# A change to a kernel

A Trainium2 kernel in Tile for eight cores. Each change is traced through the code before it is run; then its result is given, and at the end why.

## The inputs

From the reference program:

~~~python
kernel_name = 'mk_xattn_ffn_d1_seqx_r4_57e658'
~~~

The reference program's inputs, by name, type and shape, before any split over the cores:

~~~text
x: bfloat16 [4, 512, 256]
ctx_1024: bfloat16 [4, 1601, 256]
L0_xattn_Wq: bfloat16 [256, 256]
L0_xattn_bq: bfloat16 [256]
L0_xattn_Wk: bfloat16 [256, 256]
L0_xattn_bk: bfloat16 [256]
L0_xattn_Wv: bfloat16 [256, 256]
L0_xattn_bv: bfloat16 [256]
L0_xattn_Wo: bfloat16 [256, 256]
L0_xattn_bo: bfloat16 [256]
L0_ffn_gate_w: bfloat16 [8, 256]
L0_ffn_w_up: bfloat16 [8, 768, 256]
L0_ffn_w_down: bfloat16 [8, 256, 384]
L0_ffn_sg_gate: bfloat16 [384, 256]
L0_ffn_sg_up: bfloat16 [384, 256]
L0_ffn_sg_down: bfloat16 [256, 384]
~~~

## The kernel

This version passes the check below.

~~~python
from concourse import bass, mybir
from concourse.masks import make_identity
F32 = mybir.dt.float32
BF = mybir.dt.bfloat16
I32 = mybir.dt.int32
ACTF = mybir.ActivationFunctionType
ALU = mybir.AluOpType
def input_shard_spec():
    b = ("core_a", "core_b")
    return {"x": (b, None, None), "ctx_1024": (b, None, None)}
def kernel(tc, ins, outs):
    nc = tc.nc
    out = outs[0]
    x_d = ins["x"]
    ctx_d = ins["ctx_1024"]
    import contextlib
    with contextlib.ExitStack() as st:
        cst = st.enter_context(tc.sbuf_pool(name="cst", bufs=1))
        wk = st.enter_context(tc.sbuf_pool(name="wk", bufs=2))
        hp = st.enter_context(tc.sbuf_pool(name="hp", bufs=3))
        ps = st.enter_context(tc.psum_pool(name="ps", bufs=3))
        po = st.enter_context(tc.psum_pool(name="po", bufs=1))
        ET = mybir.EngineType
        startup = contextlib.ExitStack()
        startup.enter_context(tc.manual_schedule(engines={ET.Pool, ET.PE, ET.DVE, ET.Activation}))
        warm = cst.tile([128, 512], BF, name="warm")
        nc.vector.memset(warm[:], 0.0)
        par_v = nc.vector.snap(nc.vector.partition_id() & 1)
        par_p = nc.gpsimd.snap(nc.gpsimd.partition_id() & 1)
        xa = cst.tile([128, 2, 2, 256], BF, name="xa")
        nc.sync.dma_start(out=xa[:], in_=x_d[0].rearrange("(t p two) d -> p t two d", t=2, p=128, two=2))
        ctxT = cst.tile([128, 2, 512], BF, name="ctxT")
        wnat = {}
        def load_w(n, eng):
            t = cst.tile([128, 2, 256], BF, name="nat" + n)
            eng.dma_start(out=t[:], in_=ins["L0_xattn_" + n].rearrange("(c p) d -> p c d", p=128))
            wnat[n] = t
        load_w("Wk", nc.sync)
        load_w("Wv", nc.scalar)
        load_w("Wq", nc.sync)
        nc.sync.dma_start_transpose(out=ctxT[:], in_=ctx_d[0, 0:512, :])
        bqkv = cst.tile([128, 3, 2], BF, name="bqkv")
        for i, n in enumerate(("bk", "bq", "bv")):
            nc.scalar.dma_start(out=bqkv[:, i, :], in_=ins["L0_xattn_" + n].rearrange("(c p) -> p c", p=128))
        bo_bc = cst.tile([128, 256], BF, name="bo_bc")
        gate_n = cst.tile([8, 256], BF, name="gate_n")
        load_w("Wo", nc.sync)
        nc.sync.dma_start(out=bo_bc[:], in_=ins["L0_xattn_bo"][None, :].to_broadcast([128, 256]))
        nc.sync.dma_start(out=gate_n[:], in_=ins["L0_ffn_gate_w"][:, :])
        ident = cst.tile([128, 128], BF, name="ident")
        make_identity(nc, ident[:])
        mhalf = cst.tile([128, 2], F32, name="mhalf")
        nc.gpsimd.memset(mhalf[:], -0.5)
        hm = cst.tile([128, 8], F32, name="hm")
        nc.gpsimd.memset(hm[:], 1.0)
        nc.gpsimd.affine_select(out=hm[:], in_=hm[:], compare_op=ALU.is_ge, fill=0.0, base=0,
                                pattern=[[-16, 8]], channel_multiplier=1)
        nc.gpsimd.affine_select(out=hm[:], in_=hm[:], compare_op=ALU.is_ge, fill=0.0, base=15,
                                pattern=[[16, 8]], channel_multiplier=-1)
        M01 = cst.tile([128, 2, 64], BF, name="M01")
        nc.gpsimd.memset(M01[:], 1.0)
        nc.gpsimd.affine_select(out=M01[:], in_=M01[:], compare_op=ALU.is_ge, fill=0.0, base=0,
                                pattern=[[1, 2], [2, 64]], channel_multiplier=-1)
        PT = [cst.tile([128, 16, 256], BF, name="PT0"), cst.tile([128, 16, 512], BF, name="PT1")]
        V1 = cst.tile([128, 4, 16, 17], BF, name="V1")
        nc.vector.memset(V1[:, :, :, 16:17], 1.0)
        wg, wu, wd = [], [], []
        guT = cst.tile([128, 2, 384], BF, name="sgT")
        uuT = cst.tile([128, 2, 384], BF, name="suT")
        ddT = cst.tile([128, 3, 256], BF, name="sdT")
        nc.sync.dma_start_transpose(out=guT[:], in_=ins["L0_ffn_sg_gate"][:, :])
        nc.sync.dma_start_transpose(out=uuT[:], in_=ins["L0_ffn_sg_up"][:, :])
        nc.sync.dma_start_transpose(out=ddT[:], in_=ins["L0_ffn_sg_down"][:, :])
        wg.append(guT[:, :, :]); wu.append(uuT[:, :, :]); wd.append(ddT[:, :, :])
        upv = ins["L0_ffn_w_up"].rearrange("e r d -> (e r) d")
        dnv = ins["L0_ffn_w_down"].rearrange("e r d -> (e r) d")
        for e in range(0, 8, 2):
            upT = cst.tile([128, 2, 1536], BF, name=f"upT{e}")
            dnT = cst.tile([128, 3, 512], BF, name=f"dnT{e}")
            nc.sync.dma_start_transpose(out=upT[:], in_=upv[e * 768:(e + 2) * 768, :])
            nc.sync.dma_start_transpose(out=dnT[:], in_=dnv[e * 256:(e + 2) * 256, :])
            for k in range(2):
                wg.append(upT[:, :, k * 768:k * 768 + 384])
                wu.append(upT[:, :, k * 768 + 384:k * 768 + 768])
                wd.append(dnT[:, :, k * 256:(k + 1) * 256])
        def layernorm(srcs, dsts, tag, between=None):
            n = len(srcs)
            mv = wk.tile([128, n, 2], F32, name="mv", tag="mv" + tag)
            for i in range(n):
                stt = wk.tile([128, 6], F32, name="st", tag=f"st{tag}{i}")
                nc.vector.bn_stats(out=stt[:], in_=srcs[i])
                nc.vector.bn_aggr(out=mv[:, i, :], in_=stt[:])
            ve = wk.tile([128, n], F32, name="ve", tag="ve" + tag)
            nc.vector.tensor_scalar(out=ve[:], in0=mv[:, :, 1], scalar1=1e-5, scalar2=None, op0=ALU.add)
            rstd = wk.tile([128, n], F32, name="rstd", tag="rs" + tag)
            nc.gpsimd.tensor_tensor(out=rstd[:], in0=ve[:], in1=mhalf[:, 0:n], op=ALU.pow)
            if between is not None:
                between()
            for i in range(n):
                nc.vector.tensor_scalar(out=dsts[i], in0=srcs[i], scalar1=mv[:, i, 0:1], scalar2=rstd[:, i:i + 1],
                                        op0=ALU.subtract, op1=ALU.mult)
        pw = po.tile([128, 512], F32, name="pw", tag="oy")
        def fill(n):
            for _ in range(n):
                nc.tensor.matmul(pw[:], warm[:, 0:128], warm[:], start=True, stop=True)
        WT = {}
        def wtrans(n, eng):
            p = ps.tile([128, 2, 256], BF, name="ptr", tag="s")
            for c in range(2):
                for o in range(2):
                    nc.tensor.transpose(p[:, c, o * 128:(o + 1) * 128], wnat[n][:, o, c * 128:(c + 1) * 128], ident[:])
            t = cst.tile([128, 2, 256], BF, name="T" + n)
            if eng is nc.scalar:
                nc.scalar.copy(out=t[:], in_=p[:])
            else:
                nc.vector.tensor_copy(out=t[:], in_=p[:])
            WT[n] = t
        KT = cst.tile([128, 2, 512], BF, name="KT")
        QTs = cst.tile([128, 2, 256], BF, name="QTs")
        QTm = cst.tile([128, 2, 8, 256], BF, name="QTm")
        b32 = cst.tile([128, 2, 2], F32, name="b32")
        def kproj(o):
            p = ps.tile([128, 512], F32, name="pk", tag="s")
            for c in range(2):
                nc.tensor.matmul(p[:], WT["Wk"][:, c, o * 128:(o + 1) * 128], ctxT[:, c, :], start=c == 0, stop=c == 1)
            nc.scalar.activation(out=KT[:, o, :], in_=p[:], func=ACTF.Identity, bias=b32[:, 0, o:o + 1])
        def vproj(kt2):
            p = ps.tile([128, 2, 256], F32, name="pv", tag="s")
            for k in range(2):
                kt = kt2 * 2 + k
                for c in range(2):
                    nc.tensor.matmul(p[:, k, :], ctxT[:, c, kt * 128:(kt + 1) * 128], WT["Wv"][:, c, :], start=c == 0, stop=c == 1)
            nc.scalar.copy(out=V1[:, 2 * kt2:2 * kt2 + 2, :, 0:16], in_=p[:].rearrange("p k (h d) -> p k h d", h=16))
        fill(8)
        nc.scalar.activation(out=warm[:, 0:1], in_=mhalf[:, 0:1], func=ACTF.Exp)
        M = cst.tile([128, 64], BF, name="M")
        nc.vector.tensor_copy(out=M[:], in_=M01[:, bass.ds(par_v, 1), :])
        xn = cst.tile([128, 2, 256], BF, name="xn")
        xsel = [xa[:, t, bass.ds(par_v, 1), :] for t in range(2)]
        def between():
            wtrans("Wk", nc.vector)
            wtrans("Wq", nc.scalar)
            wtrans("Wv", nc.scalar)
            nc.vector.tensor_copy(out=b32[:], in_=bqkv[:, 0:2, :])
        layernorm([v[:, 0, :] for v in xsel], [xn[:, t, :] for t in range(2)], "a", between)
        fill(2)
        kproj(0)
        nc.gpsimd.memset(PT[0][:, :, 0:64], 0.0)
        p = ps.tile([128, 2, 256], BF, name="pxt", tag="s")
        for t in range(2):
            for c in range(2):
                nc.tensor.transpose(p[:, c, t * 128:(t + 1) * 128], xn[:, t, c * 128:(c + 1) * 128], ident[:])
        xnT = cst.tile([128, 2, 256], BF, name="xnT")
        nc.vector.tensor_copy(out=xnT[:], in_=p[:])
        kproj(1)
        pq = ps.tile([128, 2, 256], F32, name="pq", tag="s")
        for o in range(2):
            for c in range(2):
                nc.tensor.matmul(pq[:, o, :], WT["Wq"][:, c, o * 128:(o + 1) * 128], xnT[:, c, :], start=c == 0, stop=c == 1)
        vproj(0)
        vproj(1)
        def qs(o):
            nc.vector.tensor_scalar(out=QTs[:, o, :], in0=pq[:, o, :], scalar1=b32[:, 1, o:o + 1], scalar2=0.25,
                                    op0=ALU.add, op1=ALU.mult)
        def qm(o, m0):
            for m in range(m0, m0 + 4):
                nc.vector.tensor_scalar(out=QTm[:, o, m, :], in0=QTs[:, o, :], scalar1=hm[:, m:m + 1], scalar2=None, op0=ALU.mult)
        bvT = cst.tile([128, 2, 128], BF, name="bvT")
        nc.gpsimd.tensor_copy(out=bvT[:], in_=bqkv[:, 2, :].unsqueeze(2).to_broadcast([128, 2, 128]))
        nc.gpsimd.memset(PT[1][:, :, 0:64], 0.0)
        xb = cst.tile([128, 2, 256], F32, name="xb")
        for t in range(2):
            nc.gpsimd.tensor_tensor(out=xb[:, t, :], in0=xa[:, t, bass.ds(par_p, 1), :][:, 0, :], in1=bo_bc[:], op=ALU.add)
        o_ps = [None, None]
        s_t = {}
        def korder(t):
            return [1, 0] if t == 0 else [3, 2, 0, 1]
        def heads(t, i):
            return slice(4 * i, 4 * i + 4) if t == 0 else slice(2 * i, 2 * i + 2)
        def scores(t, i):
            s = ps.tile([128, 2, 512], F32, name="s", tag="s")
            s_t[t, i] = s
            for n, kt in enumerate(korder(t)):
                lo = 64 if n == 0 else 0
                c0, c1 = max(0, 128 * n - 64), 128 * n + 64
                for g in range(2):
                    h = (4 * i + 2 * g) if t == 0 else 2 * i + g
                    c, m = h // 8, h % 8
                    lhs = KT[:, c, kt * 128:(kt + 1) * 128]
                    if t == 0:
                        nc.tensor.matmul(s[:, g, 0:384].rearrange("p (h q) -> p h q", h=2)[:, :, c0:c1], lhs,
                                         QTm[:, c, m:m + 2, lo:128], start=True, stop=True)
                    else:
                        nc.tensor.matmul(s[:, g, c0:c1], lhs, QTm[:, c, m, 128 + lo:256], start=True, stop=True)
        def soft(t, i):
            s = s_t.pop((t, i))
            P = PT[t][:, heads(t, i), :]
            if t == 0:
                nc.scalar.activation(out=P[:, :, 64:256].rearrange("p (g h) q -> p g h q", g=2),
                                     in_=s[:, :, 0:384].rearrange("p g (h q) -> p g h q", h=2), func=ACTF.Exp)
            else:
                nc.scalar.activation(out=P[:, :, 64:512], in_=s[:, :, 0:448], func=ACTF.Exp)
            D = P[:, :, 64:192].rearrange("p h (b q) -> p h b q", b=2)
            nc.vector.tensor_tensor(out=D, in0=D, in1=M[:, None, None, :].to_broadcast([128, 4 - 2 * t, 2, 64]), op=ALU.mult)
        def pv(t, i):
            ko = korder(t)
            for h in range(16)[heads(t, i)]:
                for n, kt in enumerate(ko):
                    nc.tensor.matmul(o_ps[t][:, h, :], PT[t][:, h, 128 * n:128 * n + 128], V1[:, kt, h, :],
                                     start=n == 0, stop=n == len(ko) - 1)
        x1 = [None, None]
        xT = [None, None]
        xh = [None, None]
        xs = [None, None]
        gT = cst.tile([128, 2, 8], BF, name="gT")
        def gate_trans():
            p = po.tile([128, 2, 8], BF, name="pg", tag="m")
            for c in range(2):
                nc.tensor.transpose(p[:, c, :], gate_n[:, c * 128:(c + 1) * 128], ident[0:8, 0:8])
            nc.vector.tensor_copy(out=gT[:], in_=p[:])
        def post(t):
            o = o_ps[t]
            r = wk.tile([128, 16], F32, name="r", tag=f"r{t}")
            nc.vector.reciprocal(out=r[:], in_=o[:, :, 16])
            On = wk.tile([128, 16, 16], BF, name="On", tag=f"On{t}")
            nc.vector.tensor_tensor(out=On[:], in0=o[:, :, 0:16], in1=r[:].unsqueeze(2).to_broadcast([128, 16, 16]), op=ALU.mult)
            yield
            p = po.tile([128, 2, 128], BF, name="pOT", tag="m")
            Of = On[:].rearrange("p h d -> p (h d)")
            for c in range(2):
                nc.tensor.transpose(p[:, c, :], Of[:, c * 128:(c + 1) * 128], ident[:])
            OT = wk.tile([128, 2, 128], BF, name="OT", tag=f"OT{t}")
            nc.vector.tensor_copy(out=OT[:], in_=p[:])
            yield
            p = po.tile([128, 256], F32, name="pwo", tag="m")
            for c in range(2):
                nc.tensor.matmul(p[:], bvT[:, c, :], WT["Wo"][:, c, :], start=c == 0, stop=False)
            for c in range(2):
                nc.tensor.matmul(p[:], OT[:, c, :], WT["Wo"][:, c, :], start=False, stop=c == 1)
            x1[t] = cst.tile([128, 256], F32, name=f"x1_{t}")
            nc.vector.tensor_tensor(out=x1[t][:], in0=p[:], in1=xb[:, t, :], op=ALU.add)
            x2 = cst.tile([128, 256], BF, name=f"x2_{t}")
            layernorm([x1[t][:]], [x2[:]], f"b{t}")
            yield
            yield
            p = po.tile([128, 2, 128], BF, name="px2", tag="m")
            for c in range(2):
                nc.tensor.transpose(p[:, c, :], x2[:, c * 128:(c + 1) * 128], ident[:])
            xT[t] = cst.tile([128, 2, 128], BF, name=f"xT{t}")
            xh[t] = cst.tile([128, 2, 128], BF, name=f"xh{t}")
            nc.vector.tensor_copy(out=xT[t][:], in_=p[:])
            nc.vector.tensor_scalar(out=xh[t][:], in0=xT[t][:], scalar1=0.5, scalar2=None, op0=ALU.mult)
            yield
            p = po.tile([128, 8], F32, name="plg", tag="m")
            for c in range(2):
                nc.tensor.matmul(p[:], xT[t][:, c, :], gT[:, c, :], start=c == 0, stop=c == 1)
            lg = wk.tile([128, 8], F32, name="lg", tag=f"lg{t}")
            nc.vector.tensor_copy(out=lg[:], in_=p[:])
            mx = wk.tile([128, 8], F32, name="mx", tag=f"mx{t}")
            nc.vector.max(out=mx[:], in_=lg[:])
            nm = wk.tile([128, 1], F32, name="nm", tag=f"nm{t}")
            nc.vector.tensor_scalar(out=nm[:], in0=mx[:, 0:1], scalar1=-1.0, scalar2=None, op0=ALU.mult)
            ex = wk.tile([128, 8], F32, name="ex", tag=f"ex{t}")
            nc.scalar.activation(out=ex[:], in_=lg[:], func=ACTF.Exp, bias=nm[:])
            em = wk.tile([128, 8], F32, name="em", tag=f"em{t}")
            sm = wk.tile([128, 1], F32, name="sm", tag=f"sm{t}")
            nc.vector.scalar_tensor_tensor(out=em[:], in0=lg[:], scalar=mx[:, 1:2], in1=ex[:], op0=ALU.is_ge, op1=ALU.mult,
                                           accum_out=sm[:])
            rs = wk.tile([128, 1], F32, name="rsm", tag=f"rsm{t}")
            nc.vector.reciprocal(out=rs[:], in_=sm[:])
            comb = wk.tile([128, 8], BF, name="comb", tag=f"cb{t}")
            nc.vector.tensor_scalar(out=comb[:], in0=em[:], scalar1=rs[:], scalar2=0.5, op0=ALU.mult, op1=ALU.mult)
            D = wk.tile([128, 8, 128], BF, name="D", tag=f"D{t}")
            xs[t] = cst.tile([128, 2, 8, 128], BF, name=f"xs{t}")
            for q in range(2):
                nc.vector.tensor_tensor(out=D[:, 4 * q:4 * q + 4, :], in0=ident[:, None, :].to_broadcast([128, 4, 128]),
                                        in1=comb[:, 4 * q:4 * q + 4].unsqueeze(2).to_broadcast([128, 4, 128]), op=ALU.mult)
            yield
            for q in range(2):
                p = ps.tile([128, 2, 512], F32, name="pxs", tag="s")
                for c in range(2):
                    nc.tensor.matmul(p[:, c, :], x2[:, c * 128:(c + 1) * 128],
                                     D[:, 4 * q:4 * q + 4, :].rearrange("p e q -> p (e q)"), start=True, stop=True)
                for c in range(2):
                    ov = xs[t][:, c, 4 * q:4 * q + 4, :].rearrange("p e q -> p (e q)")
                    if c == t:
                        nc.vector.tensor_copy(out=ov, in_=p[:, c, :])
                    else:
                        nc.scalar.copy(out=ov, in_=p[:, c, :])
                yield
        y_all = cst.tile([128, 2, 256], BF, name="y_all")
        y_ps = [None, None]
        h_t = {}
        def gu(t, e):
            s = ps.tile([128, 2, 512], F32, name="gu", tag="s")
            for b, (w, rhs) in enumerate(((wg[e], xT[t][:]), (wu[e], xh[t][:] if e == 0 else xs[t][:, :, e - 1, :]))):
                for h in range(3):
                    for c in range(2):
                        nc.tensor.matmul(s[:, b, h * 128:(h + 1) * 128], w[:, c, h * 128:(h + 1) * 128], rhs[:, c, :],
                                         start=c == 0, stop=c == 1)
            th = hp.tile([128, 384], BF, name="th", tag="th")
            nc.scalar.activation(out=th[:], in_=s[:, 0, 0:384], func=ACTF.Tanh, scale=0.5)
            a = hp.tile([128, 384], BF, name="a", tag="a")
            nc.vector.scalar_tensor_tensor(out=a[:], in0=th[:], scalar=1.0, in1=s[:, 0, 0:384], op0=ALU.add, op1=ALU.mult)
            hh = hp.tile([128, 384], BF, name="hh", tag="hh")
            ub = hp.tile([128, 384], BF, name="ub", tag="ub")
            nc.scalar.copy(out=ub[:], in_=s[:, 1, 0:384])
            nc.vector.tensor_tensor(out=hh[:], in0=a[:], in1=ub[:], op=ALU.mult)
            h_t[t, e] = hh
        def down(t, e):
            if e == 0:
                y_ps[t] = po.tile([128, 256], F32, name="y", tag="oy")
            hh = h_t.pop((t, e))
            for h in range(3):
                nc.tensor.matmul(y_ps[t][:], hh[:, h * 128:(h + 1) * 128], wd[e][:, h, :],
                                 start=e == 0 and h == 0, stop=e == 8 and h == 2)
            if e == 8:
                nc.vector.tensor_tensor(out=y_all[:, t, :], in0=y_ps[t][:], in1=x1[t][:], op=ALU.add)
        def step(g):
            if g is not None:
                next(g, None)
        steps = [(0, i) for i in range(4)] + [(1, i) for i in range(8)]
        N = len(steps)
        posts = [None, None]
        qs(0)
        qm(0, 0)
        scores(0, 0)
        qm(0, 4)
        qs(1)
        scores(0, 1)
        qm(1, 0)
        startup.close()
        st.enter_context(tc.manual_schedule(engines={ET.Pool}))
        o_ps[0] = po.tile([128, 16, 17], F32, name="o0", tag="oy")
        for n, (t, i) in enumerate(steps):
            soft(t, i)
            if n == 0:
                qm(1, 4)
            if n + 2 < N:
                scores(*steps[n + 2])
            if n == 3:
                wtrans("Wo", nc.vector)
                gate_trans()
            if t == 1:
                step(posts[0])
            if (t, i) == (1, 0):
                o_ps[1] = po.tile([128, 16, 17], F32, name="o1", tag="oy")
            pv(t, i)
            if (t, i) == (0, 3):
                posts[0] = post(0)
                step(posts[0])
        for _ in posts[0]:
            pass
        posts[1] = post(1)
        units = [(t, e) for t in range(2) for e in range(9)]
        gu(*units[0])
        step(posts[1])
        gu(*units[1])
        for n in range(len(units)):
            if n + 2 < len(units):
                gu(*units[n + 2])
            down(*units[n])
            if n < 8:
                step(posts[1])
        every = cst.tile([128, 8, 512], BF, name="every")
        with tc.collective(replica_groups=[list(range(8))], shared_outs=[every[:]], sems=1) as cc:
            (recv,) = cc.sems
            inc = cc.remote_dma_broadcast_einops(every[:], y_all[:].rearrange("p t d -> p (t d)"), remote_sem=recv,
                                                 repeat="R p f -> S p R f")
            cc.wait_inc(recv, inc, acquire=[every[:]])
        for r in range(8):
            ov = out[r // 2].rearrange("(t p two) d -> two p t d", t=2, p=128, two=2)
            nc.sync.dma_start(out=ov[r % 2], in_=every[:, r, :].rearrange("p (t d) -> p t d", t=2))
~~~

## The check

Each version is built for the chip and then run in the instruction-level simulator with its race detector on. The run must end, and the outputs must be finite and agree with the reference within bounds. A version can fail by a data race, a semaphore race, a deadlock, NaN or inf, wrong values, a read of memory that it has not written, or a refusal by the build. The simulator fills memory that was never written with NaN and refuses most reads of bytes that still belong to an earlier tile. Tile gives a tile its slot at its first write; tiles of one tag take their slots in the order in which the code first writes them, while other ready work may be reordered; a deadlock over slots is found when the kernel is built. The race detector takes semaphore waits and drains, with what follows from them, as order. Queue order serves between TensorE's matmuls and transposes, except in the row-tile case below; on another engine it does not order a compute instruction's write after an earlier compute instruction's read, whatever the distance. It also counts as data races, when nothing orders them, two engines on one PSUM bank and 32-partition quadrant, reads included; two matmuls from different row tiles of one tiling mode into one bank and quadrant; and two Pool instructions in which different Q7 cores both read or both write the same 16 partitions, the cores being counted from each operand's start partition. A wait on an engine's compute instruction covers its earlier compute instructions. Most reads of SBUF or PSUM bytes last written under another tensor's name are refused, padding included.

## Change 1, to the kernel above

~~~diff
--- before.py
+++ after.py
@@ -36,17 +36,20 @@
             eng.dma_start(out=t[:], in_=ins["L0_xattn_" + n].rearrange("(c p) d -> p c d", p=128))
             wnat[n] = t
         load_w("Wk", nc.sync)
-        load_w("Wv", nc.scalar)
         load_w("Wq", nc.sync)
         nc.sync.dma_start_transpose(out=ctxT[:], in_=ctx_d[0, 0:512, :])
+        load_w("Wv", nc.sync)
         bqkv = cst.tile([128, 3, 2], BF, name="bqkv")
         for i, n in enumerate(("bk", "bq", "bv")):
-            nc.scalar.dma_start(out=bqkv[:, i, :], in_=ins["L0_xattn_" + n].rearrange("(c p) -> p c", p=128))
+            nc.sync.dma_start(out=bqkv[:, i, :], in_=ins["L0_xattn_" + n].rearrange("(c p) -> p c", p=128))
         bo_bc = cst.tile([128, 256], BF, name="bo_bc")
         gate_n = cst.tile([8, 256], BF, name="gate_n")
         load_w("Wo", nc.sync)
         nc.sync.dma_start(out=bo_bc[:], in_=ins["L0_xattn_bo"][None, :].to_broadcast([128, 256]))
         nc.sync.dma_start(out=gate_n[:], in_=ins["L0_ffn_gate_w"][:, :])
+        acw = cst.tile([128, 1], F32, name="acw")
+        nc.vector.memset(acw[:], 0.0)
+        nc.scalar.activation(out=acw[:], in_=acw[:], func=ACTF.Exp)
         ident = cst.tile([128, 128], BF, name="ident")
         make_identity(nc, ident[:])
         mhalf = cst.tile([128, 2], F32, name="mhalf")
@@ -83,22 +86,21 @@
                 wg.append(upT[:, :, k * 768:k * 768 + 384])
                 wu.append(upT[:, :, k * 768 + 384:k * 768 + 768])
                 wd.append(dnT[:, :, k * 256:(k + 1) * 256])
-        def layernorm(srcs, dsts, tag, between=None):
+        def layernorm(srcs, dsts, tag):
             n = len(srcs)
             mv = wk.tile([128, n, 2], F32, name="mv", tag="mv" + tag)
+            st6 = wk.tile([128, n, 6], F32, name="st", tag="st" + tag)
             for i in range(n):
-                stt = wk.tile([128, 6], F32, name="st", tag=f"st{tag}{i}")
-                nc.vector.bn_stats(out=stt[:], in_=srcs[i])
-                nc.vector.bn_aggr(out=mv[:, i, :], in_=stt[:])
-            ve = wk.tile([128, n], F32, name="ve", tag="ve" + tag)
-            nc.vector.tensor_scalar(out=ve[:], in0=mv[:, :, 1], scalar1=1e-5, scalar2=None, op0=ALU.add)
+                nc.vector.bn_stats(out=st6[:, i, :], in_=srcs[i])
+            for i in range(n):
+                nc.vector.bn_aggr(out=mv[:, i, :], in_=st6[:, i, :])
             rstd = wk.tile([128, n], F32, name="rstd", tag="rs" + tag)
-            nc.gpsimd.tensor_tensor(out=rstd[:], in0=ve[:], in1=mhalf[:, 0:n], op=ALU.pow)
-            if between is not None:
-                between()
-            for i in range(n):
-                nc.vector.tensor_scalar(out=dsts[i], in0=srcs[i], scalar1=mv[:, i, 0:1], scalar2=rstd[:, i:i + 1],
-                                        op0=ALU.subtract, op1=ALU.mult)
+            nc.gpsimd.tensor_scalar(out=rstd[:], in0=mv[:, :, 1], scalar1=1e-5, scalar2=-0.5, op0=ALU.add, op1=ALU.pow)
+            def finish():
+                for i in range(n):
+                    nc.vector.tensor_scalar(out=dsts[i], in0=srcs[i], scalar1=mv[:, i, 0:1], scalar2=rstd[:, i:i + 1],
+                                            op0=ALU.subtract, op1=ALU.mult)
+            return finish
         pw = po.tile([128, 512], F32, name="pw", tag="oy")
         def fill(n):
             for _ in range(n):
@@ -131,19 +133,17 @@
                 for c in range(2):
                     nc.tensor.matmul(p[:, k, :], ctxT[:, c, kt * 128:(kt + 1) * 128], WT["Wv"][:, c, :], start=c == 0, stop=c == 1)
             nc.scalar.copy(out=V1[:, 2 * kt2:2 * kt2 + 2, :, 0:16], in_=p[:].rearrange("p k (h d) -> p k h d", h=16))
-        fill(8)
-        nc.scalar.activation(out=warm[:, 0:1], in_=mhalf[:, 0:1], func=ACTF.Exp)
+        fill(5)
         M = cst.tile([128, 64], BF, name="M")
         nc.vector.tensor_copy(out=M[:], in_=M01[:, bass.ds(par_v, 1), :])
         xn = cst.tile([128, 2, 256], BF, name="xn")
         xsel = [xa[:, t, bass.ds(par_v, 1), :] for t in range(2)]
-        def between():
-            wtrans("Wk", nc.vector)
-            wtrans("Wq", nc.scalar)
-            wtrans("Wv", nc.scalar)
-            nc.vector.tensor_copy(out=b32[:], in_=bqkv[:, 0:2, :])
-        layernorm([v[:, 0, :] for v in xsel], [xn[:, t, :] for t in range(2)], "a", between)
-        fill(2)
+        fin = layernorm([v[:, 0, :] for v in xsel], [xn[:, t, :] for t in range(2)], "a")
+        wtrans("Wk", nc.vector)
+        wtrans("Wq", nc.scalar)
+        fill(1)
+        fin()
+        nc.vector.tensor_copy(out=b32[:], in_=bqkv[:, 0:2, :])
         kproj(0)
         nc.gpsimd.memset(PT[0][:, :, 0:64], 0.0)
         p = ps.tile([128, 2, 256], BF, name="pxt", tag="s")
@@ -152,13 +152,11 @@
                 nc.tensor.transpose(p[:, c, t * 128:(t + 1) * 128], xn[:, t, c * 128:(c + 1) * 128], ident[:])
         xnT = cst.tile([128, 2, 256], BF, name="xnT")
         nc.vector.tensor_copy(out=xnT[:], in_=p[:])
-        kproj(1)
+        wtrans("Wv", nc.scalar)
         pq = ps.tile([128, 2, 256], F32, name="pq", tag="s")
         for o in range(2):
             for c in range(2):
                 nc.tensor.matmul(pq[:, o, :], WT["Wq"][:, c, o * 128:(o + 1) * 128], xnT[:, c, :], start=c == 0, stop=c == 1)
-        vproj(0)
-        vproj(1)
         def qs(o):
             nc.vector.tensor_scalar(out=QTs[:, o, :], in0=pq[:, o, :], scalar1=b32[:, 1, o:o + 1], scalar2=0.25,
                                     op0=ALU.add, op1=ALU.mult)
@@ -217,21 +215,21 @@
             p = po.tile([128, 2, 8], BF, name="pg", tag="m")
             for c in range(2):
                 nc.tensor.transpose(p[:, c, :], gate_n[:, c * 128:(c + 1) * 128], ident[0:8, 0:8])
-            nc.vector.tensor_copy(out=gT[:], in_=p[:])
+            nc.vector.tensor_scalar(out=gT[:], in0=p[:], scalar1=-1.0, scalar2=None, op0=ALU.mult)
         def post(t):
             o = o_ps[t]
             r = wk.tile([128, 16], F32, name="r", tag=f"r{t}")
             nc.vector.reciprocal(out=r[:], in_=o[:, :, 16])
             On = wk.tile([128, 16, 16], BF, name="On", tag=f"On{t}")
             nc.vector.tensor_tensor(out=On[:], in0=o[:, :, 0:16], in1=r[:].unsqueeze(2).to_broadcast([128, 16, 16]), op=ALU.mult)
-            yield
+            yield "On"
             p = po.tile([128, 2, 128], BF, name="pOT", tag="m")
             Of = On[:].rearrange("p h d -> p (h d)")
             for c in range(2):
                 nc.tensor.transpose(p[:, c, :], Of[:, c * 128:(c + 1) * 128], ident[:])
             OT = wk.tile([128, 2, 128], BF, name="OT", tag=f"OT{t}")
             nc.vector.tensor_copy(out=OT[:], in_=p[:])
-            yield
+            yield "OT"
             p = po.tile([128, 256], F32, name="pwo", tag="m")
             for c in range(2):
                 nc.tensor.matmul(p[:], bvT[:, c, :], WT["Wo"][:, c, :], start=c == 0, stop=False)
@@ -239,10 +237,12 @@
                 nc.tensor.matmul(p[:], OT[:, c, :], WT["Wo"][:, c, :], start=False, stop=c == 1)
             x1[t] = cst.tile([128, 256], F32, name=f"x1_{t}")
             nc.vector.tensor_tensor(out=x1[t][:], in0=p[:], in1=xb[:, t, :], op=ALU.add)
+            yield "x1"
             x2 = cst.tile([128, 256], BF, name=f"x2_{t}")
-            layernorm([x1[t][:]], [x2[:]], f"b{t}")
-            yield
-            yield
+            fin = layernorm([x1[t][:]], [x2[:]], f"b{t}")
+            yield "stats"
+            fin()
+            yield "x2"
             p = po.tile([128, 2, 128], BF, name="px2", tag="m")
             for c in range(2):
                 nc.tensor.transpose(p[:, c, :], x2[:, c * 128:(c + 1) * 128], ident[:])
@@ -250,33 +250,30 @@
             xh[t] = cst.tile([128, 2, 128], BF, name=f"xh{t}")
             nc.vector.tensor_copy(out=xT[t][:], in_=p[:])
             nc.vector.tensor_scalar(out=xh[t][:], in0=xT[t][:], scalar1=0.5, scalar2=None, op0=ALU.mult)
-            yield
+            yield "xT"
             p = po.tile([128, 8], F32, name="plg", tag="m")
             for c in range(2):
                 nc.tensor.matmul(p[:], xT[t][:, c, :], gT[:, c, :], start=c == 0, stop=c == 1)
-            lg = wk.tile([128, 8], F32, name="lg", tag=f"lg{t}")
-            nc.vector.tensor_copy(out=lg[:], in_=p[:])
             mx = wk.tile([128, 8], F32, name="mx", tag=f"mx{t}")
-            nc.vector.max(out=mx[:], in_=lg[:])
-            nm = wk.tile([128, 1], F32, name="nm", tag=f"nm{t}")
-            nc.vector.tensor_scalar(out=nm[:], in0=mx[:, 0:1], scalar1=-1.0, scalar2=None, op0=ALU.mult)
+            nc.vector.max(out=mx[:], in_=p[:])
             ex = wk.tile([128, 8], F32, name="ex", tag=f"ex{t}")
-            nc.scalar.activation(out=ex[:], in_=lg[:], func=ACTF.Exp, bias=nm[:])
+            nc.scalar.activation(out=ex[:], in_=p[:], func=ACTF.Exp, bias=mx[:, 7:8], scale=-1.0)
+            yield "gate"
             em = wk.tile([128, 8], F32, name="em", tag=f"em{t}")
             sm = wk.tile([128, 1], F32, name="sm", tag=f"sm{t}")
-            nc.vector.scalar_tensor_tensor(out=em[:], in0=lg[:], scalar=mx[:, 1:2], in1=ex[:], op0=ALU.is_ge, op1=ALU.mult,
+            nc.vector.scalar_tensor_tensor(out=em[:], in0=p[:], scalar=mx[:, 6:7], in1=ex[:], op0=ALU.is_le, op1=ALU.mult,
                                            accum_out=sm[:])
             rs = wk.tile([128, 1], F32, name="rsm", tag=f"rsm{t}")
             nc.vector.reciprocal(out=rs[:], in_=sm[:])
-            comb = wk.tile([128, 8], BF, name="comb", tag=f"cb{t}")
+            comb = wk.tile([128, 8], F32, name="comb", tag=f"cb{t}")
             nc.vector.tensor_scalar(out=comb[:], in0=em[:], scalar1=rs[:], scalar2=0.5, op0=ALU.mult, op1=ALU.mult)
+            yield "comb"
             D = wk.tile([128, 8, 128], BF, name="D", tag=f"D{t}")
             xs[t] = cst.tile([128, 2, 8, 128], BF, name=f"xs{t}")
             for q in range(2):
-                nc.vector.tensor_tensor(out=D[:, 4 * q:4 * q + 4, :], in0=ident[:, None, :].to_broadcast([128, 4, 128]),
-                                        in1=comb[:, 4 * q:4 * q + 4].unsqueeze(2).to_broadcast([128, 4, 128]), op=ALU.mult)
-            yield
-            for q in range(2):
+                for e in range(4 * q, 4 * q + 4):
+                    nc.vector.tensor_scalar(out=D[:, e, :], in0=ident[:], scalar1=comb[:, e:e + 1], scalar2=None, op0=ALU.mult)
+                yield "D"
                 p = ps.tile([128, 2, 512], F32, name="pxs", tag="s")
                 for c in range(2):
                     nc.tensor.matmul(p[:, c, :], x2[:, c * 128:(c + 1) * 128],
@@ -287,7 +284,7 @@
                         nc.vector.tensor_copy(out=ov, in_=p[:, c, :])
                     else:
                         nc.scalar.copy(out=ov, in_=p[:, c, :])
-                yield
+                yield "xs"
         y_all = cst.tile([128, 2, 256], BF, name="y_all")
         y_ps = [None, None]
         h_t = {}
@@ -323,14 +320,14 @@
         N = len(steps)
         posts = [None, None]
         qs(0)
+        kproj(1)
         qm(0, 0)
         scores(0, 0)
         qm(0, 4)
+        vproj(0)
         qs(1)
         scores(0, 1)
         qm(1, 0)
-        startup.close()
-        st.enter_context(tc.manual_schedule(engines={ET.Pool}))
         o_ps[0] = po.tile([128, 16, 17], F32, name="o0", tag="oy")
         for n, (t, i) in enumerate(steps):
             soft(t, i)
@@ -338,30 +335,39 @@
                 qm(1, 4)
             if n + 2 < N:
                 scores(*steps[n + 2])
-            if n == 3:
+            if n == 1:
+                vproj(1)
+            if n == 2:
                 wtrans("Wo", nc.vector)
                 gate_trans()
-            if t == 1:
+            if t == 1 and i > 0:
                 step(posts[0])
+                if i in (3, 5):
+                    step(posts[0])
             if (t, i) == (1, 0):
                 o_ps[1] = po.tile([128, 16, 17], F32, name="o1", tag="oy")
             pv(t, i)
             if (t, i) == (0, 3):
                 posts[0] = post(0)
                 step(posts[0])
+        posts[1] = post(1)
+        units = [(t, e) for t in range(2) for e in range(9)]
+        step(posts[0])
+        gu(*units[0])
+        step(posts[0])
+        step(posts[1])
         for _ in posts[0]:
             pass
-        posts[1] = post(1)
-        units = [(t, e) for t in range(2) for e in range(9)]
-        gu(*units[0])
-        step(posts[1])
         gu(*units[1])
         for n in range(len(units)):
             if n + 2 < len(units):
                 gu(*units[n + 2])
+            if n < 9:
+                step(posts[1])
             down(*units[n])
-            if n < 8:
+            if n in (3, 5):
                 step(posts[1])
+        startup.close()
         every = cst.tile([128, 8, 512], BF, name="every")
         with tc.collective(replica_groups=[list(range(8))], shared_outs=[every[:]], sems=1) as cc:
             (recv,) = cc.sems
~~~

### Trace

1. Hunks in order.
   - Loads: `Wv` and the three `bqkv` rows move from the scalar queue to sync. A new [128,1] F32 tile `acw` takes a memset and an in-place Exp.
   - `layernorm`: one `st6` tile replaces the two `stt` tiles. `ve` goes, and Pool does add and pow in one `tensor_scalar`. The normalising loop is returned as `finish`.
   - Startup: `fill(5)` and `fill(1)`; `between` is unrolled; `wtrans("Wv")`, `kproj(1)` and both `vproj` move.
   - `gate_trans` negates `gT`. `post` gains yields, reads its logits from PSUM, makes `comb` F32 and builds D by `tensor_scalar`.
   - Main loop: step counts change, and `vproj(1)` and the `Wo` transpose move.
   - `startup.close()` moves to just before the collective, so PE, DVE, Activation and Pool keep written order until there. The later Pool-only manual schedule goes.

2. PSUM space: tag "s" has 3 slots of [128,2,512] F32, two banks each, making 6. "oy" and "m" take one bank each. The total is 8 banks, unchanged.

3. Does the longer fixed order deadlock on "s" at startup? The order is ptr Wk, ptr Wq, pk(0), pxt, ptr Wv, pq, pk(1), s(0,0), pv(0), s(0,1). The ptr, pk and pxt tiles are evacuated by lines written right after their matmuls. `pq` lives until `qs(1)`, which is written after `vproj(0)`. At `vproj(0)` the tiles with readers still to come are pq, s(0,0) and pv itself, which is three. At `scores(0,1)`, pq and pv have already had their readers written, so a slot can be freed. Even if pv had to take pq's slot, `qs(1)` on DVE needs only pq and `b32`, not `vproj(0)`, so there is no cycle.

4. "s" in the loop. At n=0, `soft` releases s0 before `scores(*steps[2])`; s1 and s2 are live. At n=1, s2, s3 and pv are live, and pv's ACT copy is written before `soft` of n=2. At n=2, s3, s4 and ptr Wo are live, and the DVE copy follows inside `wtrans`. At n=11 no scores are left; pxs of post(0) is alone. Each `gu` writes all three readers of its PSUM tile within itself. Three slots are enough throughout.

5. `hp` has 3 buffers. At n=0, hh(0), hh(1) and hh(2) are live; `down` of unit 0 then releases one, before `gu` of unit 3. The last trips create none. No cycle.

6. Does `post` meet a busy "m" slot? The new hold is plg, read by `em` after `yield "gate"`. Yields of post(0): On at (0,3); i=1 OT; i=2 x1; i=3 stats and x2; i=4 xT; i=5 gate and comb; i=6 D; i=7 xs. After the loop come D and then xs. post(1) starts with On, which uses no "m" tile. Its OT is in n=0 of the unit loop, when post(0) is exhausted. `pg` is written and read at n=2, before any post. So nothing asks for "m" while plg is held.

7. post(1) in the unit loop: n=0 OT, 1 x1, 2 stats, 3 x2 and then xT, 4 gate, 5 comb and then D, 6 xs, 7 D, 8 xs. `gu(1,0)` is called at n=7, after xT and xh at n=3. `gu(1,1)` is called at n=8 and reads expert 0 of `xs[1]`, written at n=6. `gu(1,5)` comes at n=12, after the second half at n=8. For t=0, `gu(0,1)` needs the first half from i=7; the second half is written before `gu(*units[1])`. Every read follows its write.

8. "oy": pw, o0, o1, y0, y1. o0's readers are in the On step at (0,3), before `pv(1,0)` writes o1. o1's are in `step(posts[1])`, before the first `down`. y0's last reader is in `down(0,8)`, ahead of `down(1,0)`. Closed by that order.

9. Moved operands. `b32` is copied before `kproj(0)`, its first reader. `WT["Wv"]` precedes both vproj calls. `pv(0,*)` reads V1 blocks 1 and 0, from `vproj(0)`; blocks 2 and 3 are first read by `pv(1,0)`, after `vproj(1)` at n=1. `KT[:,1]` is first read by `scores(0,2)`, after `kproj(1)`. `qm(1,0)` and `qm(1,4)` both precede it. `WT["Wo"]` and `gT` are written at n=2, before their uses.

10. Are the gate values still right? p now holds -lg. `max` sorts descending over exactly 8 values, so mx[7] = -max(lg) and mx[6] = -second(lg). Exp(-p + mx[7]) = exp(lg - max). `p <= mx[6]` means lg >= second. `comb` keeps the 0.5, and D is still a diagonal scaled by comb. The values agree.

11. PSUM collisions on plg: DVE `max` reads, then ACT Exp reads with bias from mx, and `em` needs ex. Data dependences order all three. `em` has one PSUM tensor input, p; the other, ex, is SBUF and the scalars are pointers, so the one-PSUM-input rule in the Trainium skill's PSUM page holds. The pxs copies by DVE and ACT take separate banks.

12. Operand rules: the pointer scalars `comb[:, e:e+1]` are F32. In `nc.gpsimd.tensor_scalar(... op0=ALU.add, op1=ALU.pow)`, mv and rstd are SBUF F32, starting at partition 0. The Trainium skill does not say whether Pool takes pow in this form; the earlier Pool line used pow as a tensor-tensor operation. (v + 1e-5)^-0.5 is the same value. A refusal remains a small doubt.

13. `st6[:, i, :]` is wholly written by bn_stats before bn_aggr. `acw` is memset before its Exp. `mhalf` loses its readers harmlessly. SBUF use shrinks by a few hundred bytes. The moved loads add no transposing queue: all the transposes stay on sync.

14. The collective now lies outside any manual schedule. Its broadcast reads y_all, written by both `down(t,8)` calls, and the output DMAs read `every` after `wait_inc(... acquire=[every[:]])`. The other printed Pool work is upstream of y_all or unread. How the collective's own Pool instructions are kept in order is not printed, so nothing rests on it.

15. No fault was found. The riskiest new access is `em`'s late read of plg across a yield; the step counts of step 6, with `for _ in posts[0]: pass` before post(1) goes beyond On, close it. Lesser doubts are Pool's fused pow and the collective's ordering. The forecast is that the check is passed.

Verdict before the run: it passes the check (chance of passing: 83 in 100).

### Result

The version was refused by the build.

~~~text
AssertionError: tensor_scalar on nc.gpsimd: op0=add and op1=pow must each be one of bypass, add, subtract, mult, max, min, is_equal, is_gt, is_ge, is_le, is_lt, the Pool engine's TENSOR_SCALAR op set (neuron-cc: NCC_IXCG966 "Instruction engine check failed (Pool)"; a bit-vector op pair is a Vector-engine-only form there, NCC_IBIR766). not_equal and the bit-vector ops run on nc.vector.tensor_scalar; divide, pow, mod and abs_max on neither engine's tensor_scalar
~~~

## Trying a fix

Step 12 found this place and left it as a small doubt. The message settles it: in `nc.gpsimd.tensor_scalar(out=rstd[:], ..., op0=ALU.add, op1=ALU.pow)` the `op1=pow` is outside Pool's TENSOR_SCALAR set, and the Vector engine's form excludes it too. The `tensor_tensor` pow with `mhalf` must return.

~~~diff
--- before.py
+++ after.py
@@ -96,5 +96,7 @@
                 nc.vector.bn_aggr(out=mv[:, i, :], in_=st6[:, i, :])
             rstd = wk.tile([128, n], F32, name="rstd", tag="rs" + tag)
-            nc.gpsimd.tensor_scalar(out=rstd[:], in0=mv[:, :, 1], scalar1=1e-5, scalar2=-0.5, op0=ALU.add, op1=ALU.pow)
+            ve = wk.tile([128, n], F32, name="ve", tag="ve" + tag)
+            nc.vector.tensor_scalar(out=ve[:], in0=mv[:, :, 1], scalar1=1e-5, scalar2=None, op0=ALU.add)
+            nc.gpsimd.tensor_tensor(out=rstd[:], in0=ve[:], in1=mhalf[:, 0:n], op=ALU.pow)
             def finish():
                 for i in range(n):
~~~

The add moves back to DVE and Pool keeps only the `tensor_tensor` pow that the passing kernel built with. `mhalf` is still written, before every `layernorm`. The small `ve` tiles add a few bytes under `wk`, and their order is DVE then Pool then DVE, without a cycle. The refusal may have hidden a later fault: the long manual schedule, the PSUM slots or the `em` read across a yield remain untested. Chance of passing: 77 in 100.

The patched version passed the check.

The run confirms that the build's objection is gone and that the rest of the change passes; the patched version was not run on a chip. The patch cures the fault for the check and gives up only the fused Pool instruction. "must return" is too strong: the restored pair is one legal way, and no run tested another. The printed code shows no second place to mend.

## Why change 1 failed

An operation is legal only in an instruction form whose set on that engine holds it, and the build applies this to each operation of a fused pair; the rule comes from the message. Before the change these lines were protected by their split: a Vector `add` into `ve`, then a Pool `tensor_tensor` with `mhalf` as the exponent. Shapes, dtypes and schedule play no part.

On a chip. The build refuses this version, so no program exists and nothing reaches a chip.

The trace in hindsight. Step 12 reached the deciding line, asked the right question and set it down as "a small doubt". It supported the line with equal values, which say nothing about legality. The assumption left unchecked was that an operation accepted in `tensor_tensor` is accepted in `tensor_scalar`.

The printed code held a warning: the kernel before the change spent a Vector `add`, a tile `ve` and a constant tile `mhalf` of -0.5 on a power whose exponent is a constant. That does not prove a refusal, but it marks the fusion as the change's one new form of Pool instruction. Step 15 should therefore have ranked it above the read of plg, which the patched version keeps and passes with.

Step 13's "`mhalf` loses its readers harmlessly" noticed the same removal and drew nothing from it.

To carry over. When a change moves an operation into another instruction form or onto another engine, check each operation of the new instruction, `op0` and `op1` alike, against the set of that form on that engine. That Pool accepts `pow` in `tensor_tensor` does not carry over to its `tensor_scalar`.
